# A change to a kernel

A Trainium2 kernel in raw Bass for eight cores. Each change is traced through the code before it is run; then its result is given, and at the end why.

## The inputs

From the reference program:

~~~python
kernel_name = 'mk_seq_preln_d1_jaxref_2048_7141a3'
~~~

The reference program's inputs, by name, type and shape, before any split over the cores:

~~~text
L0_attn_x: float32 [1, 16384, 2048]
L0_attn_W: float32 [2048, 2048]
L0_attn_lam_logit: float32 [4]
L0_attn_eta: float32 [4]
L0_attn_gamma: float32 [2048]
L0_attn_beta: float32 [2048]
L0_ffn_SU_ug: float32 [2048]
L0_ffn_SU_dp: float32 [8192]
L0_ffn_Wscale_ug: float32 [16384]
L0_ffn_Wscale_dp: float32 [2048]
L0_ffn_W_up: float32 [8192, 2048]
L0_ffn_W_gate: float32 [8192, 2048]
L0_ffn_W_down: float32 [2048, 8192]
~~~

## The kernel

This version passes the check below. Parts that the changes do not touch are left out, as marked.

~~~python
import numpy as np
import contextlib
import concourse.bass as bass
import concourse.mybir as mybir
from concourse.bass_utils import run_bass_kernel_spmd
F32 = mybir.dt.float32
BF16 = mybir.dt.bfloat16
AF = mybir.ActivationFunctionType
ALU = mybir.AluOpType
NCORE = 8
T = 2048
D = 2048
J = 8192
TC = T // 128
DC = D // 128
JC = J // 128
PREV = (NCORE - 1) * TC
NX = PREV + TC
NB = D // 64
NS = 4 * JC
EPS = 1e-5
SCALE = 64.0
RING = 6
FAR = 5.0e5
WH0 = 8
def tile_order():
    tiles = []
    p = 0
    for i in range(DC):
        tiles += [("W", i), ("P", p)]
        p += 1
    for j in range(TC):
        tiles.append(("O", j))
        for _ in range(6):
            tiles.append(("P", p))
            p += 1
    return tiles
TILES = tile_order()
XTILES = [(k, kind, i) for k, (kind, i) in enumerate(TILES) if kind != "W"]
OWN_AT = [n for n, (_, kind, _) in enumerate(XTILES) if kind == "O"]
PREV_AT = [n for n, (_, kind, _) in enumerate(XTILES) if kind == "P"]
SLOTS = [(0, 0), (0, 1), (1, 0), (1, 1), (0, 2), (1, 2), (0, 3), (1, 3)]
SLOTS += [(jc, g) for jc in range(2, JC) for g in range(4)]
LAST_SLOT = [max(n for n, s in enumerate(SLOTS) if s[0] == jc) for jc in range(JC)]
def build_nc():
    nc = bass.Bass("TRN2", target_bir_lowering=False)
    xfull = nc.dram_tensor("xfull", [PREV * 128, D], F32, kind="ExternalInput")
    xown = nc.dram_tensor("xown", [T, D], F32, kind="ExternalInput")
    wzT = nc.dram_tensor("wzT", [D, D], F32, kind="ExternalInput")
    wug = nc.dram_tensor("wug", [2 * JC, 128, DC * 128], F32, kind="ExternalInput")
    wdn = nc.dram_tensor("wdn", [NB, 128, JC * 64], F32, kind="ExternalInput")
    cpain = nc.dram_tensor("cpain", [128, 10 + PREV], F32, kind="ExternalInput")
    cpbin = nc.dram_tensor("cpbin", [128, 385 + DC + 3 * JC], F32, kind="ExternalInput")
    cpcin = nc.dram_tensor("cpcin", [128, 256], BF16, kind="ExternalInput")
    exin = nc.dram_tensor("exin", [68, T], F32, kind="ExternalInput")
    gammain = nc.dram_tensor("gammain", [1, D], F32, kind="ExternalInput")
    betain = nc.dram_tensor("betain", [1, D], F32, kind="ExternalInput")
    wsdpin = nc.dram_tensor("wsdpin", [1, D], F32, kind="ExternalInput")
    yout = nc.dram_tensor("yout", [T, D], F32, kind="ExternalOutput")
    x2_dram = nc.dram_tensor("x2_dram", [T, D], F32, kind="Internal")
    v_dram = nc.dram_tensor("v_dram", [4, 128, JC, 512], BF16, kind="Internal")
    wdh_dram = nc.dram_tensor("wdh_dram", [NB, 128, JC, 64], BF16, kind="Internal")
    top = contextlib.ExitStack()
    def sem(name):
        return top.enter_context(nc.semaphore(name))
    def sb(name, shape, dt=F32):
        return top.enter_context(nc.sbuf_tensor(name, shape, dt))
    def ps(stack, name, shape, dt=F32):
        return stack.enter_context(nc.psum_tensor(name, shape, dt))
    s_lam = sem("s_lam")
    s_const = sem("s_const")
    s_t = [sem(f"s_t{i}") for i in range(RING)]
    s_gb = sem("s_gb")
    s_x = [sem(f"s_x{i}") for i in range(3)]
    s_x2st = [sem(f"s_x2st{i}") for i in range(3)]
# ... lines 76 to 83 left out
    s_y = [sem(f"s_y{i}") for i in range(8)]
    pe_x = sem("pe_x")
    pe_xt = sem("pe_xt")
    pe_z = sem("pe_z")
# ... lines 88 to 94 left out
    pe_q = sem("pe_q")
    dv_step = sem("dv_step")
    dv_ew = sem("dv_ew")
    dv_set = sem("dv_set")
    dv_bn = sem("dv_bn")
    dv_mv = sem("dv_mv")
    dv_wz = sem("dv_wz")
    dv_pp = sem("dv_pp")
    dv_clm = sem("dv_clm")
    dv_hbn = sem("dv_hbn")
# ... lines 105 to 119 left out
    ac_xb = sem("ac_xb")
    ac_xt = sem("ac_xt")
    ac_z = sem("ac_z")
# ... lines 123 to 131 left out
    gp_rs = sem("gp_rs")
    gp_w4 = sem("gp_w4")
    gp_xb = sem("gp_xb")
    gp_hrs = sem("gp_hrs")
    gp_nb = sem("gp_nb")
    cpc_s = sb("cpc_s", [128, 256], BF16)
    h128_s = cpc_s[:, 0:128]
    i128b_s = cpc_s[:, 128:256]
    lnl = sb("lnl", [128, 5])
    nhalf = sb("nhalf", [128, 2])
    bmat = sb("bmat", [128, 128], BF16)
    amat = sb("amat", [68, T], BF16)
    clpad = sb("clpad", [128, 132], BF16)
    pppad = sb("pppad", [128, DC * 68], BF16)
    ew = sb("ew", [128, 4 * PREV])
    w4b = [sb(f"w4b{i}", [128, 4], BF16) for i in range(8)]
    mv = sb("mv", [128, 2 * NX])
    rs = sb("rs", [128, NX])
    veps = sb("veps", [128, 2])
    bst = [sb(f"bst{i}", [128, 24]) for i in range(3)]
    vscT = sb("vscT", [128, JC])
    wsgT = sb("wsgT", [128, JC])
    suT = sb("suT", [128, DC])
    K = 1024
    arena = nc.sbuf_base
    def at(name, shape, dt, off):
        return nc.alloc_sbuf_tensor_at(name, shape, dt, offset=arena + off)
    wz = at("wz", [128, DC * D], BF16, 0)
    ring = [at(f"ring{i}", [128, D], F32, (64 + 8 * i) * K) for i in range(RING)]
    xb = [at(f"xb{i}", [128, D], BF16, (112 + 4 * i) * K) for i in range(4)]
    z = [at(f"z{j}", [128, D], BF16, (128 + 4 * j) * K) for j in range(TC)]
    xnT = [at(f"xnT{i}", [128, D], BF16, (188 + 4 * i) * K) for i in range(2)]
    ex_s = at("ex_s", [68, T], F32, 128 * K)
# ... lines 165 to 173 left out
    dec = [at(f"dec{k}", [128, 128], F32, (148 + k) * K) for k in range(4)]
    cpa_s = at("cpa_s", [128, 10 + PREV], F32, 152 * K)
    lam_s = cpa_s[:, 0:10]
    expo_s = cpa_s[:, 10:10 + PREV]
    uT_s = at("uT_s", [128, DC * T], BF16, 0)
    xt = [at(f"xt{i}", [128, D], F32, (64 + 8 * i) * K) for i in range(3)]
    hg = at("hg", [128, D], F32, 88 * K)
    xh = [at(f"xh{i}", [128, D], BF16, (96 + 4 * i) * K) for i in range(4)]
    gam_b = at("gam_b", [128, D], F32, 112 * K)
    bet_b = at("bet_b", [128, D], F32, 120 * K)
# ... lines 184 to 200 left out
        pp = ps(st, "pp", [128, 512])
# ... lines 202 to 214 left out
    def hmv(j):
        return mv[:, 2 * j:2 * j + 2]
    def stat(name, j):
        col = 64 + 16 * ("sum", "ssq", "m2", "sqm", "var", "veps", "hrs", "xrs", "nb").index(name) + j
        return mv[:, col:col + 1]
    def wr_mov(i, k):
        return wr[i][:, :].rearrange("p (b c d) -> p b c d", b=8, c=4)[:, :, k, :]
    def wh_product(n, part):
        b, k = (n - 7 - WH0) // 5, (n - 7 - WH0) % 5
        return 8 * b + 2 * k + part if 0 <= b < NB and k < 4 else None
    def ut_done(g, p):
        return (16 * g + 2 * p + 2, 0) if g < 3 else (48 + 2 * (p // 2 + 1), 2 * ((p + 1) // 2))
    def uh_done(g, c):
        return (16 * g + c + 1, 0) if g < 3 else (48 + c // 2 + 1, (c + 1) // 2)
    def pe_program(pe):
        def prev_sums(n):
            i = XTILES[n][2]
            pe.wait_ge(gp_w4, i + 1)
            pe.wait_ge(ac_xb, n + 1)
            for c in range(DC):
                ins = pe.matmul(pp[:, 4 * c:4 * c + 4], xb[n % 4][:, c * 128:(c + 1) * 128],
                                w4b[i % 8][:, :], start=(i == 0 and c == 0),
                                stop=(i == PREV - 1 and c == DC - 1))
            ins.then_inc(pe_x, 1)
        def own_transposes(j, half):
            n = OWN_AT[j]
            pe.wait_ge(ac_xb, n + 1)
            if 2 * j + half:
                pe.wait_ge(ac_xt, 2 * j + half)
            for c in range(8 * half, 8 * half + 8):
                ins = pe.transpose(pt[:, (c % 8) * 128:(c % 8 + 1) * 128],
                                   xb[n % 4][:, c * 128:(c + 1) * 128], i128b_s)
                if half and c == 14:
                    ins.then_inc(pe_x, 1)
            ins.then_inc(pe_xt, 1)
        def own_z(j, first, last):
            for i in range(first, last):
                q, c = i // DC, i % DC
                m = 4 * j + q
                if i == 0:
                    pe.wait_ge(ac_xt, 2 * j + 2)
                    pe.wait_ge(dv_wz, DC)
                if c == 0 and m >= 2:
                    pe.wait_ge(ac_z, m - 1)
                ins = pe.matmul(pz[m % 2][:, :], xnT[j % 2][:, c * 128:(c + 1) * 128],
                                wz[:, c * D + q * 512:c * D + (q + 1) * 512],
                                start=(c == 0), stop=(c == DC - 1))
                if c == DC - 1:
                    ins.then_inc(pe_z, 1)
        def own_state(j, s):
            pe.wait_ge(ac_z, 4 * j + s + 1)
            ins = pe.matmul(pcl[s][0:68, :], clpad[:, 64 - 4 * j:132 - 4 * j],
                            z[j][:, s * 512:(s + 1) * 512], start=(j == 0), stop=(j == TC - 1))
            if s == 3 or j == TC - 1:
                ins.then_inc(pe_cl, 1)
        for n in range(NX):
            kind, i = XTILES[n][1:]
            back = [n - a for a in OWN_AT if a <= n]
            j, d = len(back) - 1, back[-1] if back else None
            if kind == "O":
                if j:
                    own_z(j - 1, 54, 64)
                else:
                    pe.wait_ge(s_const, 16 * 3)
                own_transposes(j, 0)
                continue
            if d == 1:
                own_transposes(j, 1)
            prev_sums(n)
            if d == 1 and j:
                if j == 1:
                    pe.wait_ge(dv_set, 1)
                for s in range(4):
                    own_state(j - 1, s)
            if d is not None and d >= 2:
                own_z(j, 0 if d == 2 else 11 * d - 23, 11 * d - 12)
        own_z(TC - 1, 54, 64)
        pe.wait_ge(dv_pp, 1)
        for s in range(4):
            for c in range(DC):
                pe.matmul(pcl[s][0:68, :], pppad[:, c * 68:(c + 1) * 68],
                          wz[:, c * D + s * 512:c * D + (s + 1) * 512], start=False, stop=False)
            own_state(TC - 1, s)
        def h_half(n):
            j, hh = n // 2, n % 2
            if n < 2:
                pe.wait_ge(dv_clm, 2 * hh + 2)
            if n == 1 or n == 2:
                pe.wait_ge(dv_clm, 4)
            if n >= 3:
                pe.wait_ge(dv_hg, n - 2)
            for s in range(2):
# ... lines 307 to 309 left out
                ins = pe.matmul(ph[n % 3][:, q], amat[:, j * 128:(j + 1) * 128], clm[:, e],
                                start=False, stop=True)
            ins.then_inc(pe_h, 1)
        def u_evacuated(done, sems):
            for want, s in zip(done, sems):
                if want:
                    pe.wait_ge(s, want)
        def u_transposes(g, p):
            pe.wait_ge(ac_xh, 4 * g + 4)
            if p >= 2:
                u_evacuated(ut_done(g, p - 2), (ac_ut, dv_ut))
            elif g:
                u_evacuated(uh_done(g - 1, DC - 2 + p), (ac_uh, dv_uh))
            for c in (2 * p, 2 * p + 1):
                for t in range(4):
                    q = (c % 2) * 512 + t * 128
                    ins = pe.transpose(put[p % 2][:, q:q + 128], xh[t][:, c * 128:(c + 1) * 128],
                                       i128b_s)
            ins.then_inc(pe_ut, 1)
        def u_hadamard(g, c):
            u_evacuated(ut_done(g, max(c // 2, 6 + c if c < 2 else 0)), (ac_ut, dv_ut))
            if c >= 2:
                u_evacuated(uh_done(g, c - 2), (ac_uh, dv_uh))
            u0 = c * T + g * 512
            pe.matmul(puh[c % 2][:, :], h128_s, uT_s[:, u0:u0 + 512],
                      start=True, stop=True).then_inc(pe_uh, 1)
# ... lines 336 to 344 left out
        def wh_matmul(n, part):
            m = wh_product(n, part)
            if m is None:
                return
            b, i = m // 8, m % 8
            pe.wait_ge(dv_wh, b + 1)
            if m >= 2:
                pe.wait_ge(ac_wh, m - 1)
            pe.matmul(pw[part][:, :], h128_s, wbf[b % 2][:, i * 512:(i + 1) * 512],
                      start=True, stop=True).then_inc(pe_wh, 1)
        def beside(n, quarter):
            if n == 2:
                u_transposes(3, 2 * quarter)
                u_transposes(3, 2 * quarter + 1)
            elif n == 3:
                for c in range(4 * quarter, 4 * quarter + 4):
                    u_hadamard(3, c)
            elif quarter % 2:
                wh_matmul(n, quarter // 2)
        def ug_products(out, w, g, n, part, done):
            for c in range(DC):
                ins = pe.matmul(out[:, :], wcb[w][:, c * 128:(c + 1) * 128],
                                uT_s[:, c * T + g * 512:c * T + (g + 1) * 512],
                                start=(c == 0), stop=(c == DC - 1))
                if c == 7:
                    beside(n, 2 * part)
            ins.then_inc(done, 1)
            beside(n, 2 * part + 1)
        for n, (jc, g) in enumerate(SLOTS):
# ... lines 374 to 384 left out
        for grp in range(16):
# ... lines 386 to 392 left out
            for quad in range(16):
# ... lines 394 to 397 left out
                for k in range(4):
                    c = quad * 4 + k
                    for t in range(4):
                        ins = pe.matmul(pd[grp % 2][t][:, :],
                                        vb[tb % 2][:, c * 512 + t * 128:c * 512 + (t + 1) * 128],
                                        wr_mov(n % 8, k), start=(c == 0), stop=(c == JC - 1))
                ins.then_inc(pe_q, 1)
    def dve_program(dv):
        steps = [0]
        def step(ins):
            steps[0] += 1
            ins.then_inc(dv_step, 1)
        def wait_step():
            dv.wait_ge(dv_step, steps[0])
        def weights_of_earlier():
            for k in range(4):
                dv.wait_ge(ac_ew, k + 1)
                e = ew[:, :].rearrange("p (i k) -> p i k", k=4)[:, :, k]
                dv.scalar_tensor_tensor(e, expo_s, FAR, e,
                                        ALU.is_lt, ALU.mult).then_inc(dv_ew, 1)
        def matrices():
            dv.wait_ge(s_const, 16 * 3)
            step(dv.memset(clpad[:, :], 0.0))
            step(dv.memset(pppad[:, :], 0.0))
            dv.wait_ge(ac_ex, 4)
            step(dv.tensor_scalar(bmf[:, :], dec[0][:, :], lam_s[:, 5:6], None, ALU.mult))
            for k in range(1, 4):
                wait_step()
                step(dv.scalar_tensor_tensor(bmf[:, :], dec[k][:, :], lam_s[:, 5 + k:6 + k],
                                             bmf[:, :], ALU.mult, ALU.add))
            wait_step()
            step(dv.tensor_mul(bmf[:, :], bmf[:, :], mge_s))
            wait_step()
            step(dv.tensor_add(bmat[:, :], bmf[:, :], i128f_s))
            for k in range(4):
                dv.wait_ge(ac_ex, 5 + k)
                step(dv.tensor_copy(clpad[:, 64 + k:65 + k], dec[k][:, 0:1]))
            dv.wait_ge(ac_ex, 9)
            step(dv.scalar_tensor_tensor(extmp[:, :], ex_s[:, :], FAR, extmp[:, :],
                                         ALU.is_lt, ALU.mult))
            step(dv.scalar_tensor_tensor(vscT[:, :], wsup_s, SCALE, sudp_s,
                                         ALU.mult, ALU.mult))
            step(dv.tensor_scalar(wsgT[:, :], wsg_s, SCALE, None, ALU.mult))
            step(dv.tensor_scalar(suT[:, :], su_s, 1.0 / (SCALE * float(np.sqrt(D))), None,
                                  ALU.mult))
            wait_step()
            dv.tensor_scalar(amat[:, :], extmp[:, :], lam_s[0:68, 9:10], None,
                             ALU.mult).then_inc(dv_set, 1)
        def aggregate(n):
            dv.wait_ge(dv_bn, n + 1)
            dv.bn_aggr(mv[:, 2 * n:2 * n + 2], bst[n % 3][:, :]).then_inc(dv_mv, 1)
        n = 0
        for k, (kind, i) in enumerate(TILES):
            r = k % RING
            dv.wait_ge(s_t[r], 16 * (k // RING + 1))
            if kind == "W":
                dv.tensor_scalar(wz[:, i * D:(i + 1) * D], ring[r][:, :], -1.0, None,
                                 ALU.mult).then_inc(dv_wz, 1)
                continue
            if n >= 3:
                dv.wait_ge(dv_mv, n - 2)
            for s in range(4):
                ins = dv.bn_stats(bst[n % 3][:, 6 * s:6 * s + 6],
                                  ring[r][:, s * 512:(s + 1) * 512])
            ins.then_inc(dv_bn, 1)
            if n:
                aggregate(n - 1)
            if n == 1:
                weights_of_earlier()
            if n == 10:
                matrices()
            n += 1
        aggregate(NX - 1)
        dv.wait_ge(pe_x, NX)
        dv.tensor_copy(pppad[:, :].rearrange("p (c m) -> p c m", m=68)[:, :, 64:68],
                       pp[:, 0:64].rearrange("p (c k) -> p c k", k=4)).then_inc(dv_pp, 1)
        for s in range(4):
            dv.wait_ge(pe_cl, TC + s)
            dv.tensor_copy(clm[:, s * 512:(s + 1) * 512], pcl[s][0:68, :]).then_inc(dv_clm, 1)
        def u_butterfly(g, k):
            lvl, sub = k // 2, k % 2
            own = uT_s[:, :].rearrange("p (c t) -> p c t", t=T)[:, :, g * 512:(g + 1) * 512]
            tmp = ubf[:, :].rearrange("p (c t) -> p c t", t=512)
            src, dst = (own, tmp) if lvl % 2 == 0 else (tmp, own)
            d = 1 << lvl
            lo, hi = [src.rearrange("p (a two d) t -> p a two d t", two=2, d=d)[:, :, i, :, :]
                      for i in range(2)]
            out = dst.rearrange("p (a two d) t -> p a two d t", two=2, d=d)[:, :, sub, :, :]
# ... lines 486 to 489 left out
            if sub == 0 and (g or k):
                dv.wait_ge(dv_bu, 8 * g + k)
            (dv.tensor_sub if sub else dv.tensor_add)(out, lo, hi).then_inc(dv_bu, 1)
        for j in range(TC):
            for hh in range(2):
                dv.wait_ge(pe_h, 2 * j + hh + 1)
                for s in range(2):
                    i = 2 * hh + s
                    ins = dv.bn_stats(bst[j % 2][:, 6 * i:6 * i + 6],
                                      ph[(2 * j + hh) % 3][:, s * 512:(s + 1) * 512])
            ins.then_inc(dv_hbn, 1)
            dv.wait_ge(dv_hbn, j + 1)
            dv.bn_aggr(hmv(j), bst[j % 2][:, :]).then_inc(dv_hmv, 1)
            if j == 0:
                dv.wait_ge(s_gb, 32)
            dv.wait_ge(dv_hmv, j + 1)
            for hh in range(2):
                half = slice(hh * 1024, (hh + 1) * 1024)
                dv.scalar_tensor_tensor(hg[:, half], ph[(2 * j + hh) % 3][:, :], hmv(j)[:, 0:1],
                                        gam_b[:, half], ALU.subtract, ALU.mult).then_inc(dv_hg, 1)
            dv.wait_ge(gp_hrs, j + 1)
            dv.wait_ge(gp_xb, j + 1)
            dv.wait_ge(dv_hg, 2 * j + 2)
            dv.scalar_tensor_tensor(xt[j % 3][:, :], hg[:, :], stat("hrs", j), xt[j % 3][:, :],
                                    ALU.mult, ALU.add, accum_out=stat("sum", j)).then_inc(dv_x2, 1)
            g, part = (j - 6) // 4, (j - 6) % 4
            if g >= 0 and part < 2:
                for k in range(4 * part, 4 * part + 4):
                    u_butterfly(g, k)
        def halves(buf, dist):
            vv = buf[:, :].rearrange("p (g two q) -> p g two q", two=2, q=dist * 64)
            return vv[:, :, 0, :], vv[:, :, 1, :]
# ... lines 522 to 545 left out
        def v_of(n):
            jc, g = SLOTS[n]
            r = n % 3
            dv.wait_ge(ac_sil, n + 1)
            dv.wait_ge(pe_up, n + 1)
            if jc >= 2 and g == 0:
                dv.wait_ge(s_vst[jc % 2], 16 * (jc // 2))
            dv.scalar_tensor_tensor(vch[jc % 2][:, g * 512:(g + 1) * 512], pu[r][:, :],
                                    vscT[:, jc:jc + 1], silb[n % 2][:, :],
                                    ALU.mult, ALU.mult).then_inc(dv_v, 1)
        for n in range(2):
            v_of(n)
        for p in range(1, 8, 2):
            dv.wait_ge(pe_ut, 24 + p + 1)
            for c in (2 * p, 2 * p + 1):
                dv.tensor_scalar(uT_s[:, c * T + 1536:c * T + 2048],
                                 put[1][:, (c % 2) * 512:(c % 2 + 1) * 512],
                                 suT[:, c:c + 1], None, ALU.mult).then_inc(dv_ut, 1)
        v_of(2)
        for c in range(1, DC, 2):
# ... lines 566 to 594 left out
    def act_program(ac):
        ac.dma_start(out=cpa_s[:, :], in_=cpain[:, :]).then_inc(s_lam, 16)
        ac.dma_start(out=cpc_s[:, :], in_=cpcin[:, :]).then_inc(s_const, 16)
        ac.dma_start(out=cpb_s[:, :], in_=cpbin[:, :]).then_inc(s_const, 16)
        ac.dma_start(out=ex_s[:, :], in_=exin[:, :]).then_inc(s_const, 16)
        ac.wait_ge(gp_lam, 1)
        ac.activation(lnl[:, :], lam_s[:, 0:5], AF.Exp, scale=-1.0).then_inc(ac_lam, 1)
        ac.wait_ge(gp_lam, 2)
        ac.activation(lnl[:, :], lnl[:, :], AF.Ln).then_inc(ac_lam, 1)
        ac.wait_ge(gp_lam, 3)
        for k in range(4):
            ac.activation(ew[:, :].rearrange("p (i k) -> p i k", k=4)[:, :, k], expo_s,
                          AF.Exp, scale=lnl[:, k:k + 1]).then_inc(ac_ew, 1)
        def matrices():
            ac.wait_ge(s_const, 16 * 3)
            for k in range(4):
                ac.activation(dec[k][:, :], td_s, AF.Exp,
                              scale=lnl[:, k:k + 1]).then_inc(ac_ex, 1)
            ac.wait_ge(dv_step, 6)
            for k in range(4):
                ac.activation(dec[k][:, 0:1], rend_s, AF.Exp,
                              scale=lnl[:, k:k + 1]).then_inc(ac_ex, 1)
            ac.activation(extmp[:, :], ex_s[:, :], AF.Exp, scale=lnl[0:68, 4:5]).then_inc(ac_ex, 1)
        def own_turned(j, half):
            ac.wait_ge(pe_xt, 2 * j + half + 1)
            if half == 0 and j >= 2:
                ac.wait_ge(pe_z, 4 * (j - 1))
            ac.copy(xnT[j % 2][:, half * 1024:(half + 1) * 1024], pt[:, :]).then_inc(ac_xt, 1)
        def own_z(j, q):
            m, n = 4 * j + q, OWN_AT[j]
            if m == 0:
                ac.wait_ge(dv_set, 1)
            ac.wait_ge(pe_z, m + 1)
            ac.wait_ge(gp_rs, n // 2 + 1)
            ac.activation(z[j][:, q * 512:(q + 1) * 512], pz[m % 2][:, :], AF.Identity,
                          scale=rs[:, n:n + 1]).then_inc(ac_z, 1)
        for n in range(NX):
            k = XTILES[n][0]
            back = [n - a for a in OWN_AT if a <= n]
            j, d = len(back) - 1, back[-1] if back else None
            if d == 1 and j:
                own_z(j - 1, 3)
            ac.wait_ge(dv_mv, n + 1)
            if n >= 4:
                ac.wait_ge(pe_x, n - 3)
            ac.activation(xb[n % 4][:, :], ring[k % RING][:, :], AF.Identity,
                          bias=mv[:, 2 * n:2 * n + 1], scale=-1.0).then_inc(ac_xb, 1)
            if n == 9:
                matrices()
            if d == 0 and j:
                own_z(j - 1, 2)
            elif d == 1 or d == 2:
                own_turned(j, d - 1)
            elif d == 4 or d == 5:
                own_z(j, d - 4)
        own_z(TC - 1, 2)
        own_z(TC - 1, 3)
        def u_turned(g, p):
            ac.wait_ge(pe_ut, 8 * g + p + 1)
            for c in (2 * p, 2 * p + 1):
                ac.activation(uT_s[:, c * T + g * 512:c * T + (g + 1) * 512],
                              put[p % 2][:, (c % 2) * 512:(c % 2 + 1) * 512], AF.Identity,
                              scale=suT[:, c:c + 1]).then_inc(ac_ut, 1)
        def u_out(g, c):
            ac.wait_ge(pe_uh, 16 * g + c + 1)
            ac.copy(uT_s[:, c * T + g * 512:c * T + (g + 1) * 512],
                    puh[c % 2][:, :]).then_inc(ac_uh, 1)
        def square(j):
            ac.wait_ge(dv_x2, j + 1)
            ac.activation(z[j][:, :], xt[j % 3][:, :], AF.Square,
                          accum_out=stat("ssq", j)).then_inc(ac_sq, 1)
        def normalize(j):
            ac.wait_ge(gp_nb, j + 1)
            ac.activation(xh[j % 4][:, :], xt[j % 3][:, :], AF.Identity, bias=stat("nb", j),
                          scale=stat("xrs", j)).then_inc(ac_xh, 1)
        def cast(jc, part):
            i, h = 2 * jc + part // 2, part % 2
            ac.wait_ge(s_wst[i % 3], 16 * (i // 3 + 1))
            if jc < 2:
                ac.wait_ge(pe_h, 28)
            else:
                ac.wait_ge(pe_up, LAST_SLOT[jc - 2] + 1)
            ac.copy(wcb[i % 4][:, h * 1024:(h + 1) * 1024],
                    wst[i % 3][:, h * 1024:(h + 1) * 1024]).then_inc(ac_wc, 1)
        def silu(n):
            ac.wait_ge(pe_gate, n + 1)
            if n < 2:
                ac.wait_ge(pe_h, 2 * TC)
            else:
                ac.wait_ge(dv_v, n - 1)
            jc = SLOTS[n][0]
            ac.activation(silb[n % 2][:, :], pg[n % 3][:, :], AF.Silu,
                          scale=wsgT[:, jc:jc + 1]).then_inc(ac_sil, 1)
        def wh_out(n, part):
            m = wh_product(n, part)
            if m is None:
                return
            b, i = m // 8, m % 8
            ac.wait_ge(pe_wh, m + 1)
            if b >= 2 and i == 0:
                ac.wait_ge(s_wdh[b % 2], 16 * (b // 2))
            ac.mul(who[b % 2][:, i * 512:(i + 1) * 512], pw[part][:, :],
                   1.0 / float(np.sqrt(J))).then_inc(ac_wh, 1)
# ... lines 698 to 729 left out
        def load_x2(n):
            tb, dq, t = n // 16, n // 4 % 4, n % 4
            r = (tb * 4 + t) * 128
            if n >= 8:
                ac.wait_ge(s_y[n % 8], 16 * (n // 8))
            ac.dma_start(out=xe[n % 8][:, :],
                         in_=x2_dram[r:r + 128, dq * 512:(dq + 1) * 512]).then_inc(s_x2[n % 8], 16)
# ... lines 737 to 740 left out
        for n in range(64):
# ... lines 742 to 744 left out
            ac.dma_start(out=yout[r:r + 128, dq * 512:(dq + 1) * 512],
                         in_=xe[n % 8][:, :]).then_inc(s_y[n % 8], 16)
            if n % 4 == 3 and n + 8 < 64 + 4:
                for k in range(n + 5, n + 9):
                    if 8 <= k < 64:
                        load_x2(k)
        for i in range(8):
            ac.wait_ge(s_y[i], 16 * 8)
    def sp_program(sy):
        xcount = [0]
        for k, (kind, i) in enumerate(TILES):
            if k >= RING:
                before = TILES[k - RING]
                if before[0] == "W":
                    sy.wait_ge(dv_wz, before[1] + 1)
                else:
                    sy.wait_ge(ac_xb, xcount[0] + 1)
                    xcount[0] += 1
            src = {"W": wzT, "P": xfull, "O": xown}[kind]
            sy.dma_start(out=ring[k % RING][:, :],
                         in_=src[i * 128:(i + 1) * 128, :]).then_inc(s_t[k % RING], 16)
        def load_x(j):
            sy.dma_start(out=xt[j % 3][:, :],
                         in_=xown[j * 128:(j + 1) * 128, :]).then_inc(s_x[j % 3], 16)
        def load_w(i):
            if i >= 3:
                sy.wait_ge(ac_wc, 2 * (i - 2))
            sy.dma_start(out=wst[i % 3][:, :], in_=wug[i, :, :]).then_inc(s_wst[i % 3], 16)
        sy.wait_ge(ac_xb, NX)
        load_x(0)
        sy.wait_ge(pe_x, NX)
        sy.dma_start(out=gam_b[:, :], in_=gammain[0:1, :].broadcast_to([128, D])).then_inc(s_gb, 16)
        sy.dma_start(out=bet_b[:, :], in_=betain[0:1, :].broadcast_to([128, D])).then_inc(s_gb, 16)
        load_x(1)
        load_x(2)
        for j in range(TC):
            sy.wait_ge(dv_x2, j + 1)
            sy.dma_start(out=x2_dram[j * 128:(j + 1) * 128, :],
                         in_=xt[j % 3][:, :]).then_inc(s_x2st[j % 3], 16)
            if j + 3 < TC:
                sy.wait_ge(s_x2st[j % 3], 16 * (j // 3 + 1))
                sy.wait_ge(ac_xh, j + 1)
# ... lines 787 to 791 left out
        def load_v(tb, p):
            sy.dma_start(out=vb[tb % 2][:, p * 4096:(p + 1) * 4096],
                         in_=v_dram[tb, :, p * 8:(p + 1) * 8, :].rearrange("q c t -> q (c t)")
                         ).then_inc(s_vp[p], 16)
        def load_wr(n):
            dq, quad = n // 16 % 4, n % 16
            sy.dma_start(out=wr[n % 8][:, :].rearrange("q (b k) -> q b k", b=8),
                         in_=wdh_dram[dq * 8:(dq + 1) * 8, :, quad * 4:(quad + 1) * 4, :]
                         .rearrange("b q c d -> q b (c d)")).then_inc(s_wr[n % 8], 16)
        load_w(3)
        for i in range(3):
            sy.wait_ge(s_x2st[i], 16 * (6 if i == 0 else 5))
        sy.wait_ge(ac_xh, TC)
        sy.dma_start(out=win[:, :], in_=wdn[0, :, :]).then_inc(s_wdn, 16)
        for n in range(NS):
# ... lines 807 to 835 left out
        sy.wait_ge(ac_sil, NS)
        sy.dma_start(out=wsd_b[:, :], in_=wsdpin[0:1, :].broadcast_to([128, D])).then_inc(s_wsd, 16)
        for n in range(8, 256):
            tb, q = n // 64, n % 64
            sy.wait_ge(pe_q, n - 7)
            load_wr(n)
            if tb < 3 and q >= 16 and q % 4 == 0 and q < 48:
                if tb and q == 16:
                    sy.wait_ge(pe_q, 64 * tb)
                load_v(tb + 1, (q - 16) // 4)
    def pool_program(gp):
        steps = [0]
        def step(ins):
            steps[0] += 1
            ins.then_inc(gp_step, 1)
        def wait_step():
            gp.wait_ge(gp_step, steps[0])
        step(gp.memset(nhalf[:, :], -0.5))
        wait_step()
        gp.wait_ge(s_lam, 16)
        gp.tensor_scalar(lam_s[:, 0:5], lam_s[:, 0:5], 80.0, -80.0, ALU.min,
                         ALU.max).then_inc(gp_lam, 1)
        gp.wait_ge(ac_lam, 1)
        gp.tensor_scalar(lnl[:, :], lnl[:, :], 1.0, 1.0, ALU.add, ALU.mult).then_inc(gp_lam, 1)
        gp.wait_ge(ac_lam, 2)
        gp.tensor_scalar(lnl[:, :], lnl[:, :], -1.0, 1.0, ALU.mult, ALU.mult).then_inc(gp_lam, 1)
        for p in range(NX // 2):
            gp.wait_ge(dv_mv, 2 * p + 2)
            if p:
                gp.wait_ge(gp_rs, p)
            var = mv[:, 4 * p:4 * p + 4].rearrange("q (n two) -> q n two", two=2)[:, :, 1]
            step(gp.tensor_scalar(veps[:, :], var, EPS, 1.0, ALU.add, ALU.mult))
            wait_step()
            gp.tensor_tensor(rs[:, 2 * p:2 * p + 2], veps[:, :], nhalf[:, :],
                             ALU.pow).then_inc(gp_rs, 1)
            gp.wait_ge(gp_rs, p + 1)
            for n in (2 * p, 2 * p + 1):
                kind, i = XTILES[n][1:]
                if kind == "O":
                    continue
                if i == 0:
                    gp.wait_ge(dv_ew, 4)
                if i >= 8:
                    gp.wait_ge(pe_x, PREV_AT[i - 8] + 1)
                gp.tensor_scalar(w4b[i % 8][:, :], ew[:, 4 * i:4 * i + 4], rs[:, n:n + 1], 1.0,
                                 ALU.mult, ALU.mult).then_inc(gp_w4, 1)
        def add_beta(j):
            gp.wait_ge(s_x[j % 3], 16 * (j // 3 + 1))
            gp.tensor_tensor(xt[j % 3][:, :], xt[j % 3][:, :], bet_b[:, :],
                             ALU.add).then_inc(gp_xb, 1)
        gp.wait_ge(s_gb, 32)
        add_beta(0)
        add_beta(1)
        for j in range(TC):
            gp.wait_ge(dv_hmv, j + 1)
            step(gp.tensor_scalar(stat("veps", j), hmv(j)[:, 1:2], EPS, 1.0, ALU.add, ALU.mult))
            wait_step()
            gp.tensor_tensor(stat("hrs", j), stat("veps", j), nhalf[:, 0:1],
                             ALU.pow).then_inc(gp_hrs, 1)
            if j + 2 < TC:
                add_beta(j + 2)
# ... lines 897 to 906 left out
            gp.tensor_scalar(stat("nb", j), stat("m2", j), stat("xrs", j), -1.0, ALU.mult,
                             ALU.mult).then_inc(gp_nb, 1)
        for n in range(NS):
            jc, g = SLOTS[n]
# ... lines 911 to 933 left out
def _hadamard(n):
    h = np.array([[1.0]], dtype=np.float64)
    while h.shape[0] < n:
        h = np.block([[h, h], [h, -h]])
    return h
_NC_CACHE = [None]
def kernel(**inputs):
    import ml_dtypes
    x = np.asarray(inputs["L0_attn_x"])
    W = np.asarray(inputs["L0_attn_W"])
# ... lines 944 to 956 left out
    wzT = np.ascontiguousarray(W.T)
    def by_j(w):
        return w.reshape(JC, 128, DC, 128).transpose(0, 3, 2, 1).reshape(JC, 128, DC * 128)
    def columns(v):
        return np.ascontiguousarray(v.reshape(-1, 128).T).astype(np.float32)
# ... lines 962 to 1006 left out
~~~

## The check

Each version is built for the chip and then run in the instruction-level simulator with its race detector on. The run must end, and the outputs must be finite and agree with the reference within bounds. A version can fail by a data race, a semaphore race, a deadlock, NaN or inf, wrong values, a read of memory that it has not written, or a refusal by the build. The simulator fills memory that was never written with NaN and refuses most reads of bytes that still belong to an earlier tile. The race detector takes semaphore waits and drains, with what follows from them, as order. Queue order serves between TensorE's matmuls and transposes, except in the row-tile case below; on another engine it does not order a compute instruction's write after an earlier compute instruction's read, whatever the distance. It also counts as data races, when nothing orders them, two engines on one PSUM bank and 32-partition quadrant, reads included; two matmuls from different row tiles of one tiling mode into one bank and quadrant; and two Pool instructions in which different Q7 cores both read or both write the same 16 partitions, the cores being counted from each operand's start partition. A wait on an engine's compute instruction covers its earlier compute instructions. Most reads of SBUF or PSUM bytes last written under another tensor's name are refused, padding included.

## Change 1, to the kernel above

~~~diff
--- before.py
+++ after.py
@@ -20,25 +20,19 @@
 NS = 4 * JC
 EPS = 1e-5
 SCALE = 64.0
-RING = 6
+RING = 11
 FAR = 5.0e5
 WH0 = 8
 def tile_order():
     tiles = []
-    p = 0
-    for i in range(DC):
-        tiles += [("W", i), ("P", p)]
-        p += 1
     for j in range(TC):
         tiles.append(("O", j))
-        for _ in range(6):
-            tiles.append(("P", p))
-            p += 1
+        tiles += [("P", 7 * j + p) for p in range(7)]
     return tiles
-TILES = tile_order()
-XTILES = [(k, kind, i) for k, (kind, i) in enumerate(TILES) if kind != "W"]
-OWN_AT = [n for n, (_, kind, _) in enumerate(XTILES) if kind == "O"]
-PREV_AT = [n for n, (_, kind, _) in enumerate(XTILES) if kind == "P"]
+XTILES = tile_order()
+OWN_AT = [n for n, (kind, _) in enumerate(XTILES) if kind == "O"]
+PREV_AT = [n for n, (kind, _) in enumerate(XTILES) if kind == "P"]
+Z_BY = [0, 4, 13, 22, 31, 40, 49, 58]
 SLOTS = [(0, 0), (0, 1), (1, 0), (1, 1), (0, 2), (1, 2), (0, 3), (1, 3)]
 SLOTS += [(jc, g) for jc in range(2, JC) for g in range(4)]
 LAST_SLOT = [max(n for n, s in enumerate(SLOTS) if s[0] == jc) for jc in range(JC)]
@@ -69,7 +63,9 @@
         return stack.enter_context(nc.psum_tensor(name, shape, dt))
     s_lam = sem("s_lam")
     s_const = sem("s_const")
-    s_t = [sem(f"s_t{i}") for i in range(RING)]
+    s_w = sem("s_w")
+    s_p = [sem(f"s_p{i}") for i in range(RING)]
+    s_o = [sem("s_o0"), sem("s_o1")]
     s_gb = sem("s_gb")
     s_x = [sem(f"s_x{i}") for i in range(3)]
     s_x2st = [sem(f"s_x2st{i}") for i in range(3)]
@@ -98,7 +94,7 @@
     dv_set = sem("dv_set")
     dv_bn = sem("dv_bn")
     dv_mv = sem("dv_mv")
-    dv_wz = sem("dv_wz")
+    dv_cs = sem("dv_cs")
     dv_pp = sem("dv_pp")
     dv_clm = sem("dv_clm")
     dv_hbn = sem("dv_hbn")
@@ -144,9 +140,12 @@
     clpad = sb("clpad", [128, 132], BF16)
     pppad = sb("pppad", [128, DC * 68], BF16)
     ew = sb("ew", [128, 4 * PREV])
-    w4b = [sb(f"w4b{i}", [128, 4], BF16) for i in range(8)]
+    ones = sb("ones", [128, 128], BF16)
+    csum = sb("csum", [128, 4])
+    w8b = [sb(f"w8b{i}", [128, 8], BF16) for i in range(8)]
     mv = sb("mv", [128, 2 * NX])
-    rs = sb("rs", [128, NX])
+    rs = sb("rs", [128, 4])
+    rso = sb("rso", [128, TC])
     veps = sb("veps", [128, 2])
     bst = [sb(f"bst{i}", [128, 24]) for i in range(3)]
     vscT = sb("vscT", [128, JC])
@@ -157,8 +156,9 @@
     def at(name, shape, dt, off):
         return nc.alloc_sbuf_tensor_at(name, shape, dt, offset=arena + off)
     wz = at("wz", [128, DC * D], BF16, 0)
-    ring = [at(f"ring{i}", [128, D], F32, (64 + 8 * i) * K) for i in range(RING)]
-    xb = [at(f"xb{i}", [128, D], BF16, (112 + 4 * i) * K) for i in range(4)]
+    ring = [at(f"ring{i}", [128, D], BF16, (64 + 4 * i) * K) for i in range(RING)]
+    xo = [at(f"xo{i}", [128, D], F32, (108 + 8 * i) * K) for i in range(2)]
+    xb = at("xb", [128, D], BF16, 124 * K)
     z = [at(f"z{j}", [128, D], BF16, (128 + 4 * j) * K) for j in range(TC)]
     xnT = [at(f"xnT{i}", [128, D], BF16, (188 + 4 * i) * K) for i in range(2)]
     ex_s = at("ex_s", [68, T], F32, 128 * K)
@@ -176,8 +176,8 @@
     lam_s = cpa_s[:, 0:10]
     expo_s = cpa_s[:, 10:10 + PREV]
     uT_s = at("uT_s", [128, DC * T], BF16, 0)
-    xt = [at(f"xt{i}", [128, D], F32, (64 + 8 * i) * K) for i in range(3)]
-    hg = at("hg", [128, D], F32, 88 * K)
+    hg = at("hg", [128, D], F32, 64 * K)
+    xt = [at(f"xt{i}", [128, D], F32, (72 + 8 * i) * K) for i in range(3)]
     xh = [at(f"xh{i}", [128, D], BF16, (96 + 4 * i) * K) for i in range(4)]
     gam_b = at("gam_b", [128, D], F32, 112 * K)
     bet_b = at("bet_b", [128, D], F32, 120 * K)
@@ -228,24 +228,21 @@
         return (16 * g + c + 1, 0) if g < 3 else (48 + c // 2 + 1, (c + 1) // 2)
     def pe_program(pe):
         def prev_sums(n):
-            i = XTILES[n][2]
+            i = XTILES[n][1]
+            pe.wait_ge(s_p[i % RING], 16 * (i // RING + 1))
             pe.wait_ge(gp_w4, i + 1)
-            pe.wait_ge(ac_xb, n + 1)
             for c in range(DC):
-                ins = pe.matmul(pp[:, 4 * c:4 * c + 4], xb[n % 4][:, c * 128:(c + 1) * 128],
-                                w4b[i % 8][:, :], start=(i == 0 and c == 0),
-                                stop=(i == PREV - 1 and c == DC - 1))
-            ins.then_inc(pe_x, 1)
+                pe.matmul(pp[:, 4 * c:4 * c + 4], ring[i % RING][:, c * 128:(c + 1) * 128],
+                          w8b[i % 8][:, 0:4], start=(i == 0 and c == 0), stop=False)
+            pe.matmul(pp[:, 64:68], ones[:, :], w8b[i % 8][:, 4:8],
+                      start=False, stop=(i == PREV - 1)).then_inc(pe_x, 1)
         def own_transposes(j, half):
-            n = OWN_AT[j]
-            pe.wait_ge(ac_xb, n + 1)
+            pe.wait_ge(ac_xb, j + 1)
             if 2 * j + half:
                 pe.wait_ge(ac_xt, 2 * j + half)
             for c in range(8 * half, 8 * half + 8):
                 ins = pe.transpose(pt[:, (c % 8) * 128:(c % 8 + 1) * 128],
-                                   xb[n % 4][:, c * 128:(c + 1) * 128], i128b_s)
-                if half and c == 14:
-                    ins.then_inc(pe_x, 1)
+                                   xb[:, c * 128:(c + 1) * 128], i128b_s)
             ins.then_inc(pe_xt, 1)
         def own_z(j, first, last):
             for i in range(first, last):
@@ -253,7 +250,7 @@
                 m = 4 * j + q
                 if i == 0:
                     pe.wait_ge(ac_xt, 2 * j + 2)
-                    pe.wait_ge(dv_wz, DC)
+                    pe.wait_ge(s_w, 16 * DC)
                 if c == 0 and m >= 2:
                     pe.wait_ge(ac_z, m - 1)
                 ins = pe.matmul(pz[m % 2][:, :], xnT[j % 2][:, c * 128:(c + 1) * 128],
@@ -267,28 +264,25 @@
                             z[j][:, s * 512:(s + 1) * 512], start=(j == 0), stop=(j == TC - 1))
             if s == 3 or j == TC - 1:
                 ins.then_inc(pe_cl, 1)
+        pe.wait_ge(dv_step, 1)
         for n in range(NX):
-            kind, i = XTILES[n][1:]
-            back = [n - a for a in OWN_AT if a <= n]
-            j, d = len(back) - 1, back[-1] if back else None
-            if kind == "O":
-                if j:
-                    own_z(j - 1, 54, 64)
-                else:
+            j, d = n // 8, n % 8
+            if d == 0:
+                if j == 0:
                     pe.wait_ge(s_const, 16 * 3)
                 own_transposes(j, 0)
+                if j:
+                    own_z(j - 1, Z_BY[7], 64)
+                own_transposes(j, 1)
                 continue
-            if d == 1:
-                own_transposes(j, 1)
             prev_sums(n)
-            if d == 1 and j:
+            if d == 2 and j:
                 if j == 1:
                     pe.wait_ge(dv_set, 1)
                 for s in range(4):
                     own_state(j - 1, s)
-            if d is not None and d >= 2:
-                own_z(j, 0 if d == 2 else 11 * d - 23, 11 * d - 12)
-        own_z(TC - 1, 54, 64)
+            own_z(j, Z_BY[d - 1], Z_BY[d])
+        own_z(TC - 1, Z_BY[7], 64)
         pe.wait_ge(dv_pp, 1)
         for s in range(4):
             for c in range(DC):
@@ -417,8 +411,6 @@
                                         ALU.is_lt, ALU.mult).then_inc(dv_ew, 1)
         def matrices():
             dv.wait_ge(s_const, 16 * 3)
-            step(dv.memset(clpad[:, :], 0.0))
-            step(dv.memset(pppad[:, :], 0.0))
             dv.wait_ge(ac_ex, 4)
             step(dv.tensor_scalar(bmf[:, :], dec[0][:, :], lam_s[:, 5:6], None, ALU.mult))
             for k in range(1, 4):
@@ -446,31 +438,34 @@
         def aggregate(n):
             dv.wait_ge(dv_bn, n + 1)
             dv.bn_aggr(mv[:, 2 * n:2 * n + 2], bst[n % 3][:, :]).then_inc(dv_mv, 1)
-        n = 0
-        for k, (kind, i) in enumerate(TILES):
-            r = k % RING
-            dv.wait_ge(s_t[r], 16 * (k // RING + 1))
-            if kind == "W":
-                dv.tensor_scalar(wz[:, i * D:(i + 1) * D], ring[r][:, :], -1.0, None,
-                                 ALU.mult).then_inc(dv_wz, 1)
-                continue
+        step(dv.memset(ones[:, :], 1.0))
+        step(dv.memset(clpad[:, :], 0.0))
+        step(dv.memset(pppad[:, :], 0.0))
+        weights_of_earlier()
+        for n, (kind, i) in enumerate(XTILES):
+            if kind == "O":
+                x = xo[i % 2]
+                dv.wait_ge(s_o[i % 2], 16 * (i // 2 + 1))
+            else:
+                x = ring[i % RING]
+                dv.wait_ge(s_p[i % RING], 16 * (i // RING + 1))
             if n >= 3:
                 dv.wait_ge(dv_mv, n - 2)
             for s in range(4):
-                ins = dv.bn_stats(bst[n % 3][:, 6 * s:6 * s + 6],
-                                  ring[r][:, s * 512:(s + 1) * 512])
+                ins = dv.bn_stats(bst[n % 3][:, 6 * s:6 * s + 6], x[:, s * 512:(s + 1) * 512])
             ins.then_inc(dv_bn, 1)
             if n:
                 aggregate(n - 1)
-            if n == 1:
-                weights_of_earlier()
-            if n == 10:
+            if n == 2:
                 matrices()
-            n += 1
         aggregate(NX - 1)
-        dv.wait_ge(pe_x, NX)
-        dv.tensor_copy(pppad[:, :].rearrange("p (c m) -> p c m", m=68)[:, :, 64:68],
-                       pp[:, 0:64].rearrange("p (c k) -> p c k", k=4)).then_inc(dv_pp, 1)
+        dv.wait_ge(pe_x, PREV)
+        dv.tensor_copy(csum[:, :], pp[:, 64:68]).then_inc(dv_cs, 1)
+        dv.wait_ge(dv_cs, 1)
+        dv.tensor_sub(pppad[:, :].rearrange("p (c m) -> p c m", m=68)[:, :, 64:68],
+                      pp[:, 0:64].rearrange("p (c k) -> p c k", k=4),
+                      csum[:, :].rearrange("p (o k) -> p o k", o=1).broadcast_to([128, DC, 4])
+                      ).then_inc(dv_pp, 1)
         for s in range(4):
             dv.wait_ge(pe_cl, TC + s)
             dv.tensor_copy(clm[:, s * 512:(s + 1) * 512], pcl[s][0:68, :]).then_inc(dv_clm, 1)
@@ -610,44 +605,41 @@
             for k in range(4):
                 ac.activation(dec[k][:, :], td_s, AF.Exp,
                               scale=lnl[:, k:k + 1]).then_inc(ac_ex, 1)
-            ac.wait_ge(dv_step, 6)
+            ac.wait_ge(dv_step, 7)
             for k in range(4):
                 ac.activation(dec[k][:, 0:1], rend_s, AF.Exp,
                               scale=lnl[:, k:k + 1]).then_inc(ac_ex, 1)
             ac.activation(extmp[:, :], ex_s[:, :], AF.Exp, scale=lnl[0:68, 4:5]).then_inc(ac_ex, 1)
+        def own_centred(j):
+            n = OWN_AT[j]
+            ac.wait_ge(dv_mv, n + 1)
+            if j:
+                ac.wait_ge(pe_xt, 2 * j)
+            ac.activation(xb[:, :], xo[j % 2][:, :], AF.Identity,
+                          bias=mv[:, 2 * n:2 * n + 1], scale=-1.0).then_inc(ac_xb, 1)
         def own_turned(j, half):
             ac.wait_ge(pe_xt, 2 * j + half + 1)
             if half == 0 and j >= 2:
                 ac.wait_ge(pe_z, 4 * (j - 1))
             ac.copy(xnT[j % 2][:, half * 1024:(half + 1) * 1024], pt[:, :]).then_inc(ac_xt, 1)
         def own_z(j, q):
-            m, n = 4 * j + q, OWN_AT[j]
+            m = 4 * j + q
             if m == 0:
                 ac.wait_ge(dv_set, 1)
             ac.wait_ge(pe_z, m + 1)
-            ac.wait_ge(gp_rs, n // 2 + 1)
+            ac.wait_ge(gp_rs, j + 1)
             ac.activation(z[j][:, q * 512:(q + 1) * 512], pz[m % 2][:, :], AF.Identity,
-                          scale=rs[:, n:n + 1]).then_inc(ac_z, 1)
-        for n in range(NX):
-            k = XTILES[n][0]
-            back = [n - a for a in OWN_AT if a <= n]
-            j, d = len(back) - 1, back[-1] if back else None
-            if d == 1 and j:
+                          scale=rso[:, j:j + 1]).then_inc(ac_z, 1)
+        for j in range(TC):
+            own_centred(j)
+            own_turned(j, 0)
+            own_turned(j, 1)
+            if j == 0:
+                matrices()
+            else:
                 own_z(j - 1, 3)
-            ac.wait_ge(dv_mv, n + 1)
-            if n >= 4:
-                ac.wait_ge(pe_x, n - 3)
-            ac.activation(xb[n % 4][:, :], ring[k % RING][:, :], AF.Identity,
-                          bias=mv[:, 2 * n:2 * n + 1], scale=-1.0).then_inc(ac_xb, 1)
-            if n == 9:
-                matrices()
-            if d == 0 and j:
-                own_z(j - 1, 2)
-            elif d == 1 or d == 2:
-                own_turned(j, d - 1)
-            elif d == 4 or d == 5:
-                own_z(j, d - 4)
-        own_z(TC - 1, 2)
+            for q in range(3):
+                own_z(j, q)
         own_z(TC - 1, 3)
         def u_turned(g, p):
             ac.wait_ge(pe_ut, 8 * g + p + 1)
@@ -751,18 +743,11 @@
         for i in range(8):
             ac.wait_ge(s_y[i], 16 * 8)
     def sp_program(sy):
-        xcount = [0]
-        for k, (kind, i) in enumerate(TILES):
-            if k >= RING:
-                before = TILES[k - RING]
-                if before[0] == "W":
-                    sy.wait_ge(dv_wz, before[1] + 1)
-                else:
-                    sy.wait_ge(ac_xb, xcount[0] + 1)
-                    xcount[0] += 1
-            src = {"W": wzT, "P": xfull, "O": xown}[kind]
-            sy.dma_start(out=ring[k % RING][:, :],
-                         in_=src[i * 128:(i + 1) * 128, :]).then_inc(s_t[k % RING], 16)
+        for j in range(TC):
+            if j:
+                sy.wait_ge(ac_xb, j)
+            sy.dma_start(out=xo[j % 2][:, :],
+                         in_=xown[j * 128:(j + 1) * 128, :]).then_inc(s_o[j % 2], 16)
         def load_x(j):
             sy.dma_start(out=xt[j % 3][:, :],
                          in_=xown[j * 128:(j + 1) * 128, :]).then_inc(s_x[j % 3], 16)
@@ -770,9 +755,11 @@
             if i >= 3:
                 sy.wait_ge(ac_wc, 2 * (i - 2))
             sy.dma_start(out=wst[i % 3][:, :], in_=wug[i, :, :]).then_inc(s_wst[i % 3], 16)
-        sy.wait_ge(ac_xb, NX)
+        last = PREV - 1
+        sy.wait_ge(s_p[last % RING], 16 * (last // RING + 1))
+        sy.wait_ge(pe_x, PREV - 2)
+        sy.wait_ge(pe_xt, 2 * TC)
         load_x(0)
-        sy.wait_ge(pe_x, NX)
         sy.dma_start(out=gam_b[:, :], in_=gammain[0:1, :].broadcast_to([128, D])).then_inc(s_gb, 16)
         sy.dma_start(out=bet_b[:, :], in_=betain[0:1, :].broadcast_to([128, D])).then_inc(s_gb, 16)
         load_x(1)
@@ -850,7 +837,17 @@
             ins.then_inc(gp_step, 1)
         def wait_step():
             gp.wait_ge(gp_step, steps[0])
+        def load_prev(i):
+            if i >= RING:
+                gp.wait_ge(pe_x, i - RING + 1)
+            gp.dma_start(out=ring[i % RING][:, :],
+                         in_=xfull[i * 128:(i + 1) * 128, :]).then_inc(s_p[i % RING], 16)
         step(gp.memset(nhalf[:, :], -0.5))
+        for i in range(DC):
+            gp.dma_start(out=wz[:, i * D:(i + 1) * D],
+                         in_=wzT[i * 128:(i + 1) * 128, :]).then_inc(s_w, 16)
+        for i in range(RING):
+            load_prev(i)
         wait_step()
         gp.wait_ge(s_lam, 16)
         gp.tensor_scalar(lam_s[:, 0:5], lam_s[:, 0:5], 80.0, -80.0, ALU.min,
@@ -861,24 +858,29 @@
         gp.tensor_scalar(lnl[:, :], lnl[:, :], -1.0, 1.0, ALU.mult, ALU.mult).then_inc(gp_lam, 1)
         for p in range(NX // 2):
             gp.wait_ge(dv_mv, 2 * p + 2)
-            if p:
-                gp.wait_ge(gp_rs, p)
             var = mv[:, 4 * p:4 * p + 4].rearrange("q (n two) -> q n two", two=2)[:, :, 1]
             step(gp.tensor_scalar(veps[:, :], var, EPS, 1.0, ALU.add, ALU.mult))
             wait_step()
-            gp.tensor_tensor(rs[:, 2 * p:2 * p + 2], veps[:, :], nhalf[:, :],
-                             ALU.pow).then_inc(gp_rs, 1)
-            gp.wait_ge(gp_rs, p + 1)
-            for n in (2 * p, 2 * p + 1):
-                kind, i = XTILES[n][1:]
-                if kind == "O":
-                    continue
+            r = rs[:, 2 * (p % 2):2 * (p % 2) + 2]
+            step(gp.tensor_tensor(r, veps[:, :], nhalf[:, :], ALU.pow))
+            wait_step()
+            own = XTILES[2 * p][0] == "O"
+            if own:
+                gp.tensor_scalar(rso[:, p // 4:p // 4 + 1], r[:, 0:1], -1.0, 1.0, ALU.mult,
+                                 ALU.mult).then_inc(gp_rs, 1)
+            for n in ((2 * p + 1,) if own else (2 * p, 2 * p + 1)):
+                i = XTILES[n][1]
                 if i == 0:
                     gp.wait_ge(dv_ew, 4)
                 if i >= 8:
-                    gp.wait_ge(pe_x, PREV_AT[i - 8] + 1)
-                gp.tensor_scalar(w4b[i % 8][:, :], ew[:, 4 * i:4 * i + 4], rs[:, n:n + 1], 1.0,
-                                 ALU.mult, ALU.mult).then_inc(gp_w4, 1)
+                    gp.wait_ge(pe_x, i - 7)
+                step(gp.tensor_scalar(w8b[i % 8][:, 0:4], ew[:, 4 * i:4 * i + 4],
+                                      r[:, n % 2:n % 2 + 1], 1.0, ALU.mult, ALU.mult))
+                wait_step()
+                gp.tensor_scalar(w8b[i % 8][:, 4:8], w8b[i % 8][:, 0:4], mv[:, 2 * n:2 * n + 1],
+                                 1.0, ALU.mult, ALU.mult).then_inc(gp_w4, 1)
+                if i >= 3 and i + RING - 3 < PREV:
+                    load_prev(i + RING - 3)
         def add_beta(j):
             gp.wait_ge(s_x[j % 3], 16 * (j // 3 + 1))
             gp.tensor_tensor(xt[j % 3][:, :], xt[j % 3][:, :], bet_b[:, :],
~~~

### Trace

1. The hunks, in order.
 - Constants: RING 6→11. Tiles become 16 groups of one O and seven P (PREV=112, NX=128). Z_BY is added.
 - Semaphores: s_t and dv_wz go; s_w, s_p[11], s_o[2] and dv_cs come.
 - SBUF: ones, csum, w8b (8 columns) and rso are new, and rs shrinks to 4 columns.
 - Arena: ring is bf16 at 64–108K, xo at 108–124K, xb at 124–128K. hg moves to 64K and xt to 72–96K.
 - PE: prev_sums reads ring directly and adds a ones matmul into pp[:,64:68]; transposes and own_z are re-placed.
 - DVE: memsets and weights come first, matrices run at n==2, and the end uses csum and tensor_sub.
 - ACT: the loop runs per j. SP: loads xo only. Pool: casting loads of wz and ring, then w8b.

2. Signs. Before, xb = mean−x and wz = −W. Now xb is still mean−x, wz is +W, and `rso` is r times −1.0, so z = rs(x−mean)W as before. The earlier rows gave Σ(mean−x)w against −W. Now pp − csum = Σxw − Σmean·w against +W, which is the same. The ones matmul gives each output partition Σ_p w8b[p,4+k], and columns 4:8 hold w·mean. The values agree up to bf16 rounding.

3. Does pp[:,64:68] accumulate properly? Only i=0, c=0 has start=True, which clears the bank's bits. Columns 64:68 are first written with start=False onto clear bits, so they overwrite, then add. This is the first-matmul-only idiom the Trainium skill's PSUM page gives for groups in one bank. All the writes come from TensorE in issue order.

4. Casting loads. `gp.dma_start(out=wz..., in_=wzT...)` goes F32→BF16 on the Pool queue; the skill's DMA page ties cast to SWDGE. s_w receives 16 DMAs and PE waits 256, the total, so no partial count is used.

5. Ring reuse. load_prev(11) is called at i=3 and waits pe_x 1, so tile 0 is consumed. At i=50, tile 58 goes to slot 3, waiting pe_x 48, so tile 47 (slot 3) is done. The last call is i=103, tile 111, pe_x 101, tile 100. Could DVE's bn_stats still be reading the slot? PE waited gp_w4, which followed dv_mv for that tile, which followed dv_bn. The chain covers it. Each s_p slot has one load in flight.

6. xo and xb. SP loads j after ac_xb ≥ j, so tile j−2's ACT read is complete, and its DVE read too, since own_centred waits dv_mv. xb is single: own_centred(j) waits pe_xt 2j, both halves of j−1. Both are ordered.

7. Pool neighbours. Can rs[:, 2*(p%2)...] be overwritten at p while p−2 still reads? The w8b[0:4] instructions are steps followed by wait_step. The rso read precedes such a step in the same p, and that wait covers it. veps is read by a pow that is itself waited. w8b[i%8] at i waits pe_x i−7, that is tile i−8 finished, which also implies its gp_w4 instruction. The second w8b instruction reads columns 0:4 after wait_step. rs columns follow n%2: O is at 0, and 2p+1 at 1. rso column p//4 equals j, since O sits at 2p=8j.

8. dv_step. ones, clpad and pppad give 1, 2, 3; bmf gives 4, then k=1..3 gives 5, 6, 7. ACT's rewrite of dec waits 7, the last read of dec[3]. PE's wait on 1 covers ones. The later wait_step in matrices covers both memsets before clpad copies.

9. Deadlock, the start. Pool issues 16+11 DMAs with no waits, then produces gp_lam; ACT gives ac_ew and DVE gives dv_ew. DVE reaches n=1 and emits dv_mv 1. ACT centres tile 0, PE transposes, ACT turns both halves, then ACT runs matrices. DVE at n=2 aggregates tile 1 first, so Pool's dv_mv 2 arrives, then meets ACT's ac_ex. dv_set follows, and own_z(0,0) proceeds.

10. Middle trip, j=5. At n=40 PE does transposes(5,0), own_z(4,58..64), then transposes(5,1), which waits ac_xt 11. ACT's order is own_centred(5), turned(5,0) (pe_z 16, already met), turned(5,1), own_z(4,3) (pe_z 20, met), own_z(5,0..2). PE's own_z(5) needs ac_z 19, from own_z(4,2), already past. Its q=1 needs ac_z 20, from own_z(4,3). own_state(4,·) at d==2 needs up to ac_z 20. No cycle. Pool pair p needs dv_mv 2p+2, hence tile 2p+2 loaded; P tiles are issued eight ahead and the O tile needs only an older ac_xb. pz reuse keeps its ac_z m−1 wait. At the end, own_z(15,58..64) gives pe_z 64 and ACT finishes.

11. xnT[0] and z[15] share 188–192K. own_z(15,0) waits pe_z 61, after every read of xnT[0] for j=14. Earlier matrices ran before any xnT write; now xnT[0] is written first. The tensors of lines 165–173 are left out. Those with printed addresses (ex_s 128K, dec 148K, cpa_s 152K) are clear of 188K, and z[0]'s first write waits dv_set.

12. Hand-over of 64–128K. SP waits s_p[1] ≥ 176 (111%11=1; tiles 1,12..111 are 11 loads), pe_x 110 and pe_xt 32. Tiles 110 and 111 sit in slots 0 and 1, 64–72K, where hg now lies. hg is first written by DVE after pe_x 112. xt, 72–96K, covers slots 2..7, whose last tiles are 101..106; xh covers slots 8..10 with tiles 107..109, and xo[0]. gam_b and bet_b cover xo and xb, whose readers all precede pe_xt 32. xt and hg are fully written before being read. Left-out tensors aliasing 64–96K see the same total span; win's load waits the last stores and ac_xh.

13. The end on DVE. pe_x PREV is the true total now that O tiles no longer increment it. csum is copied, dv_cs waited, then tensor_sub has one PSUM tensor (pp) and one SBUF tensor, a zero-stride broadcast to [128,16,4], output [128,16,4] bf16 in SBUF. Legal; PE touches pp no more. hmv's reuse of mv follows pe_x 112, which implies Pool's and ACT's reads are done.

14. Space: +256 ones, +16 csum, +64 w8b, +64 rso, −496 rs gives about −96 bytes before padding. Semaphores grow by 8 net; the total cannot be formed from the printed lines.

15. Weighing. No fault found. The riskiest new access is xt loaded over ring slots while tiles 110 and 111 are unfinished; `sy.wait_ge(pe_x, PREV - 2)` with hg at 64K closes it. Remaining doubt lies in unseen aliases and bf16 accuracy. A pass is forecast.

Verdict before the run: it passes the check (chance of passing: 85 in 100).

### Result

The version passed the check. It also gave the right result on a Trainium2 chip.

## Why change 1 passed

A near version deadlocked:

~~~text
DeadlockException: Deadlock detected!
simulate(): machine quiescent with 5 timeline(s) still parked — deadlock:
  Core 0: PL waits for an instruction of its own.
  Core 0: PL is stuck at I-25795 (EventSemaphore, just before kernel.py:864): gp_rs (Sem211) is 1 and must be >= 2. PL I-25832 (TensorScalarPtr, kernel.py:871) would add 1, but comes 37 instructions after this wait, on the same engine; 14 more instructions would add to it.
[cut]
~~~

From that version to this one:

~~~diff
--- before.py
+++ after.py
@@ -859,6 +859,4 @@
         for p in range(NX // 2):
             gp.wait_ge(dv_mv, 2 * p + 2)
-            if p:
-                gp.wait_ge(gp_rs, p)
             var = mv[:, 4 * p:4 * p + 4].rearrange("q (n two) -> q n two", two=2)[:, :, 1]
             step(gp.tensor_scalar(veps[:, :], var, EPS, 1.0, ALU.add, ALU.mult))
~~~

The place most easily broken is Pool's pair loop. `gp_rs` used to be raised once per pair, and `gp.wait_ge(gp_rs, p + 1)` after the pow, repeated by `gp.wait_ge(gp_rs, p)` at the top of the next pair, kept the new `veps` write behind the previous pow. Now only the branch `if own:` raises it, for p = 0, 4, 8 ..., 60, so 16 times in all.

The near version kept that wait. Pair 0 gives 1, so p = 1 passes, and p = 2 asks for 2. The next increment belongs to p = 4, later in Pool's own stream. The message says this: `gp_rs` is 1, must be 2, and the increment "comes 37 instructions after this wait, on the same engine". One done, one named and "14 more" make 16.

The version that passed drops the wait, and `step(gp.tensor_tensor(r, veps[:, :], nhalf[:, :], ALU.pow))` with `wait_step()` takes over its ordering: the pow has finished before `veps` is written again. ACT's `ac.wait_ge(gp_rs, j + 1)` asks for 1 to 16, which matches the 16 increments.

The deciding rule comes from code and message: an engine cannot pass a wait whose missing increments all lie behind it on that engine. The near version on a chip: not run.

The trace in hindsight. The forecast was right. Step 7 decided the ordering: `wait_step` after the pow replaces the removed wait, and the one after each `w8b[0:4]` write orders the reuse of `rs`. No step counted `gp_rs` (16 increments against ACT's 1 to 16), which is the count the near version broke.

Step 10, "needs dv_mv 2p+2, hence tile 2p+2 loaded", fails at p = 63: there is no tile 128, and `aggregate(NX - 1)` after the loop gives dv_mv 128. Nothing there deadlocks.

The other numbers recount correctly. Steps 11, 12 and 14 left unseen aliases and totals open; the simulator pass settles them for the checker, and the correct chip result settles bf16 accuracy for that run.

To carry over. When a change makes a semaphore rise in only some loop trips, recount every wait on it, the producing engine's own included, and check what then orders the buffers that a dropped wait protected.
